# A change to a kernel

A Trainium2 kernel in Tile. Each change is traced through the code before it is run; then its result is given, and at the end why.

## The inputs

From the reference program:

~~~python
kernel_name = 'mk_macaron_d1_jaxref_r4_0ed17a'
~~~

The reference program's inputs, by name, type and shape:

~~~text
L0_attn_x: float32 [4, 1024, 512]
L0_attn_W_in: float32 [2048, 512]
L0_attn_conv_w: float32 [1024, 4]
L0_attn_conv_b: float32 [1024]
L0_attn_Wx: float32 [160, 1024]
L0_attn_dt_ln_w: float32 [128]
L0_attn_b_ln_w: float32 [16]
L0_attn_c_ln_w: float32 [16]
L0_attn_Wdt: float32 [1024, 128]
L0_attn_dt_bias: float32 [1024]
L0_attn_A: float32 [1024, 16]
L0_attn_D: float32 [1024]
L0_attn_Wout: float32 [512, 1024]
L0_ffn_gate_w: float32 [1408, 512]
L0_ffn_up_w: float32 [1408, 512]
L0_ffn_down_w: float32 [512, 1408]
L0_ffn_gate_s: float32 [1408]
L0_ffn_up_s: float32 [1408]
L0_ffn_down_s: float32 [512]
~~~

## The kernel

This version passes the check below.

~~~python
from contextlib import ExitStack
import concourse.bass as bass
import concourse.tile as tile
from concourse import mybir
from concourse.masks import make_identity
from concourse._compat import with_exitstack
F32 = mybir.dt.float32
AF = mybir.ActivationFunctionType
ALU = mybir.AluOpType
PSUM = bass.MemoryType.PSUM
P = 128
B, L, H = 4, 1024, 512
I, N, K, R = 1024, 16, 4, 128
INTER = 1408
EPS = 1e-5
KH = H // P
NI = I // P
NF = INTER // P
T = 256
J = T // P
CPB = L // T
NCS = B * CPB
Q = 32
S = P // Q
NS = N // S
BC = 2 * N
RO = R + BC
HEAD = 10
LEAD = 13
RING = 17
@with_exitstack
def macaron_kernel(ctx: ExitStack, tc: tile.TileContext, a: dict, out: bass.AP):
    nc = tc.nc
    const = ctx.enter_context(tc.tile_pool(name="const", bufs=1))
    small = ctx.enter_context(tc.tile_pool(name="small", bufs=4))
    p1 = ctx.enter_context(tc.tile_pool(name="p1", bufs=1))
    p2 = ctx.enter_context(tc.tile_pool(name="p2", bufs=2))
    p3 = ctx.enter_context(tc.tile_pool(name="p3", bufs=3))
    p4 = ctx.enter_context(tc.tile_pool(name="p4", bufs=4))
    p8 = ctx.enter_context(tc.tile_pool(name="p8", bufs=8))
    ring = ctx.enter_context(tc.tile_pool(name="ring", bufs=RING))
    dram = ctx.enter_context(tc.tile_pool(name="scratch", bufs=1, space=bass.MemoryType.DRAM))
    dram4 = ctx.enter_context(tc.tile_pool(name="scratch4", bufs=4, space=bass.MemoryType.DRAM))
    ps_a = ctx.enter_context(tc.tile_pool(name="ps_a", bufs=4, space=PSUM))
    ps_y = ctx.enter_context(tc.tile_pool(name="ps_y", bufs=1, space=PSUM))
    ps_m = ctx.enter_context(tc.tile_pool(name="ps_m", bufs=3, space=PSUM))
    yps = ps_y.tile([P, 2, T], F32, name="yps")
    ident = const.tile([P, P], F32, name="ident")
    make_identity(nc, ident)
    neg_half = const.tile([P, 4], F32, name="neg_half")
    nc.gpsimd.memset(neg_half, -0.5)
    fold = const.tile([P, Q], F32, name="fold")
    nc.vector.tensor_tensor(fold, ident[:, 0:Q], ident[:, Q : 2 * Q], ALU.add)
    for s in range(2, S):
        nc.vector.tensor_tensor(fold, fold, ident[:, s * Q : (s + 1) * Q], ALU.add)
    gate_s = const.tile([P, NF], F32, name="gate_s")
    up_s = const.tile([P, NF], F32, name="up_s")
    conv_w = const.tile([P, NI, K], F32, name="conv_w")
    conv_b = const.tile([P, NI], F32, name="conv_b")
    dt_b = const.tile([P, NI], F32, name="dt_b")
    d_w = const.tile([P, NI], F32, name="d_w")
    a_w = const.tile([P, NI * S, NS], F32, name="a_w")
    ln_w = const.tile([P, RO], F32, name="ln_w")
    ds2 = const.tile([P, H], F32, name="ds2")
    w_x = const.tile([P, NI, RO], F32, name="w_x")
    w_dt = const.tile([P, I], F32, name="w_dt")
    state = const.tile([P, NI * S, NS], F32, name="state")
    back = const.tile([P, KH, K - 1], F32, name="back")
    def load_small():
        nc.scalar.dma_start(out=gate_s, in_=a["gate_s"])
        nc.scalar.dma_start(out=up_s, in_=a["up_s"])
        for t, n in ((conv_w, "conv_w"), (conv_b, "conv_b"), (dt_b, "dt_bias"), (d_w, "D"), (a_w, "A")):
            nc.scalar.dma_start(out=t, in_=a[n])
        for o, n, m in ((0, "dt_ln_w", R), (R, "b_ln_w", N), (R + N, "c_ln_w", N)):
            nc.scalar.dma_start(out=ln_w[:, o : o + m], in_=a[n].partition_broadcast(P))
        nc.scalar.dma_start(out=ds2, in_=a["down_s"].partition_broadcast(P))
        nc.vector.tensor_scalar(ds2, ds2, 0.5, None, ALU.mult)
    def load(**kw):
        return tc.keep_in_program_order(nc.sync.dma_start(**kw))
    def load_resident():
        load(out=w_x, in_=a["Wx"].rearrange("(k p) o -> p k o", p=P))
        load(out=w_dt, in_=a["Wdt"])
    class Work:
        def __init__(self, cost, vector, emit, blocks=(), until=None):
            self.cost, self.vector, self.emit = cost, vector, emit
            self.blocks, self.until = blocks, until or self
    queue = []
    given, held = {}, {}
    def fetch():
        while queue and sum(map(len, held.values())) < LEAD:
            w = queue[0]
            got = given.setdefault(id(w), [])
            name, it = w.blocks[len(got)]
            t = ring.tile([P, H], F32, tag="w", name=f"w_{name}")
            load(out=t, in_=a[name][it])
            got.append(t)
            held.setdefault(id(w.until), []).append(t)
            if len(got) == len(w.blocks):
                queue.pop(0)
    stores = []
    def store(out, in_):
        stores.append([0, out, in_])
    def write(age=0):
        while stores and stores[0][0] >= age:
            _, out, in_ = stores.pop(0)
            load(out=out, in_=in_)
    def do(w):
        if w.blocks:
            got = given.pop(id(w))
            assert len(got) == len(w.blocks)
            w.emit(got)
        else:
            w.emit()
        held.pop(id(w), None)
        fetch()
        for x in stores:
            x[0] += 1
        write(2)
    NOTHING = Work(0, 0, lambda: None)
    def then(f, *args):
        return Work(0, 0, lambda: f(*args))
    def cols(t):
        return t.rearrange("p (k o) -> p k o", k=KH)
    x1 = [dram.tile([P, H], F32, name=f"x1_{r}") for r in range(B * L // P)]
    x2 = [dram.tile([P, H], F32, name=f"x2_{r}") for r in range(B * L // P)]
    def stats(src, name):
        stt = small.tile([P, nc.vector.BN_STATS_DIM], F32, tag="st", name=f"st{name}")
        mv = small.tile([P, nc.vector.BN_AGGR_DIM], F32, tag="mv", name=f"mv{name}")
        ve = small.tile([P, 1], F32, tag="ve", name=f"ve{name}")
        rs = small.tile([P, 1], F32, tag="rs", name=f"rs{name}")
        nb = small.tile([P, 1], F32, tag="nb", name=f"nb{name}")
        nc.vector.bn_stats(stt, src)
        nc.vector.bn_aggr(mv, stt)
        nc.gpsimd.tensor_scalar(ve, mv[:, 1:2], EPS, None, ALU.add)
        nc.gpsimd.tensor_tensor(rs, ve, neg_half[:, 0:1], ALU.pow)
        nc.gpsimd.tensor_scalar(nb, mv[:, 0:1], rs, -1.0, ALU.mult, ALU.mult)
        xn = p3.tile([P, H], F32, tag="xn", name=f"xn{name}")
        nc.scalar.activation(xn, src, AF.Identity, bias=nb, scale=rs)
        return xn
    def flip(xn, dst, name):
        tp = ps_m.tile([P, KH, P], F32, tag="mm", name=f"tp{name}")
        for k in range(KH):
            nc.tensor.transpose(tp[:, k, :], xn[:, k * P : (k + 1) * P], ident)
        nc.scalar.copy(dst, tp)
    class FFN:
        def __init__(self, name, halves):
            self.name, self.halves = name, halves
            self.n = len(halves) * T
            self.x = {}
        def load(self, h):
            write()
            stage, c = self.halves[h]
            for j in range(J):
                r = c * J + j
                t = self.x[h, j] = p8.tile([P, H], F32, tag="xf", name=f"xf{self.name}_{h}_{j}")
                load(out=t, in_=a["x"][r * P : (r + 1) * P, :] if stage == 1 else x2[r])
        def stats(self, h, j):
            return stats(self.x[h, j], f"f{self.name}_{h}_{j}")
        def flip(self, xn, h, j):
            if not hasattr(self, "xT"):
                self.xT = p1.tile([P, KH, 2 * T], F32, tag="fxT", name=f"fxT{self.name}")
            o = h * T + j * P
            flip(xn, self.xT[:, :, o : o + P], f"f{self.name}_{h}_{j}")
        def product(self, name, it, t):
            o = ps_m.tile([P, 2 * T], F32, tag="mm", name=f"{name}{self.name}_{it}")
            w = cols(t)
            for k in range(KH):
                nc.tensor.matmul(
                    o[:, : self.n], lhsT=w[:, k, :], rhs=self.xT[:, k, : self.n],
                    start=(k == 0), stop=(k == KH - 1),
                )
            return o[:, : self.n]
        def gate(self):
            self.done = 0
            def part(it):
                def emit(w):
                    if it == 0:
                        self.hd = p1.tile([P, NF, 2 * T], F32, tag="hd", name=f"hd{self.name}")
                    gp = self.product("gate_w", it, w[0])
                    nc.scalar.activation(
                        self.hd[:, it, : self.n], gp, AF.Copy, scale=gate_s[:, it : it + 1]
                    )
                    if it % 4 == 3 or it == NF - 1:
                        h = self.hd[:, self.done : it + 1, : self.n]
                        nc.scalar.activation(h, h, AF.Silu)
                        self.done = it + 1
                return Work(KH * self.n, 0, emit, [("gate_w", it)])
            return [part(it) for it in range(NF)]
        def up(self):
            def part(it):
                def emit(w):
                    up = self.product("up_w", it, w[0])
                    h = self.hd[:, it, : self.n]
                    nc.vector.scalar_tensor_tensor(h, up, up_s[:, it : it + 1], h, ALU.mult, ALU.mult)
                return Work(KH * self.n, self.n, emit, [("up_w", it)])
            return [part(it) for it in range(NF)]
        def down(self):
            parts = [(h, j) for h in range(len(self.halves)) for j in range(J)]
            wd = []
            def part(h, j):
                def emit(w=None):
                    wd.extend(w or [])
                    nm = f"{self.name}_{h}_{j}"
                    op = ps_m.tile([P, H], F32, tag="mm", name=f"fo{nm}")
                    o = h * T + j * P
                    for it in range(NF):
                        nc.tensor.matmul(
                            op, lhsT=self.hd[:, it, o : o + P], rhs=wd[it],
                            start=(it == 0), stop=(it == NF - 1),
                        )
                    x = self.x[h, j]
                    tmp = p2.tile([P, H], F32, tag="tmp", name=f"tmp{nm}")
                    nc.vector.tensor_tensor(tmp, op, ds2, ALU.mult)
                    nc.gpsimd.tensor_tensor(x, x, tmp, ALU.add)
                    stage, c = self.halves[h]
                    r = c * J + j
                    store(x1[r] if stage == 1 else out[r * P : (r + 1) * P, :], x)
                return Work(NF * H, H, emit, [("down_w", it) for it in range(NF)] if h + j == 0 else ())
            r = [part(h, j) for h, j in parts]
            r[0].until = r[-1]
            return r
    st = {k: {} for k in range(NCS)}
    def prep_load(k):
        write()
        for j in range(J):
            x = st[k]["xi", j] = p4.tile([P, H], F32, tag="xi", name=f"xi{k}_{j}")
            load(out=x, in_=x1[k * J + j])
    def prep_stats(k, j):
        return stats(st[k]["xi", j], f"m{k}_{j}")
    def prep_flip(k, j, xn):
        if j == 0:
            xnT = st[k]["xnT"] = p1.tile([P, KH, K - 1 + T], F32, tag="xnT", name=f"mxT{k}")
            if k % CPB == 0:
                nc.gpsimd.memset(xnT[:, :, 0 : K - 1], 0.0)
            else:
                nc.gpsimd.tensor_copy(xnT[:, :, 0 : K - 1], back)
        xnT = st[k]["xnT"]
        o = K - 1 + j * P
        flip(xn, xnT[:, :, o : o + P], f"m{k}_{j}")
        if j == J - 1:
            nc.gpsimd.tensor_copy(back, xnT[:, :, T : T + K - 1])
    def prep_conv(k):
        def part(i):
            def emit(w):
                if i == 0:
                    st[k]["u"] = p2.tile([P, NI, T], F32, tag="u", name=f"u{k}")
                u = st[k]["u"]
                hp = ps_m.tile([P, 512], F32, tag="mm", name=f"hp{k}_{i}")
                w = cols(w[0])
                for kk in range(KH):
                    nc.tensor.matmul(
                        hp[:, : K - 1 + T], lhsT=w[:, kk, :], rhs=st[k]["xnT"][:, kk, :],
                        start=(kk == 0), stop=(kk == KH - 1),
                    )
                nc.scalar.activation(
                    u[:, i, :], hp[:, 0:T], AF.Identity,
                    bias=conv_b[:, i : i + 1], scale=conv_w[:, i, 0:1],
                )
                for q in range(1, K):
                    nc.vector.scalar_tensor_tensor(
                        u[:, i, :], hp[:, q : q + T], conv_w[:, i, q : q + 1], u[:, i, :],
                        ALU.mult, ALU.add,
                    )
                if i == NI - 1:
                    nc.scalar.activation(u, u, AF.Silu)
            return Work(KH * T, 3 * T, emit, [("W_in", i)])
        return [part(i) for i in range(NI)]
    def prep_params(k):
        d = st[k]
        sn = [None] * J
        parts = ((0, R), (R, N), (R + N, N))
        def product(j):
            def emit():
                if j == 0:
                    d["sp"] = ps_m.tile([P, J, T], F32, tag="mm", name=f"sp{k}")
                sp = d["sp"]
                nm = f"{k}_{j}"
                c = slice(j * P, (j + 1) * P)
                for i in range(NI):
                    nc.tensor.matmul(
                        sp[:, j, :RO], lhsT=d["u"][:, i, c], rhs=w_x[:, i, :],
                        start=(i == 0), stop=(i == NI - 1),
                    )
                sq = p1.tile([P, RO], F32, tag="sq", name=f"sq{nm}")
                ss = small.tile([P, 3], F32, tag="ss", name=f"ss{nm}")
                rr = small.tile([P, 3], F32, tag="rr", name=f"rr{nm}")
                for q, (o, m) in enumerate(parts):
                    nc.scalar.activation(
                        sq[:, o : o + m], sp[:, j, o : o + m], AF.Square, accum_out=ss[:, q : q + 1]
                    )
                nc.gpsimd.tensor_scalar(ss[:, 0:1], ss[:, 0:1], 1.0 / R, EPS, ALU.mult, ALU.add)
                nc.gpsimd.tensor_scalar(ss[:, 1:3], ss[:, 1:3], 1.0 / N, EPS, ALU.mult, ALU.add)
                nc.gpsimd.tensor_tensor(rr, ss, neg_half[:, 0:3], ALU.pow)
                sn[j] = p2.tile([P, RO], F32, tag="sn", name=f"sn{nm}")
                for q, (o, m) in enumerate(parts):
                    nc.vector.scalar_tensor_tensor(
                        sn[j][:, o : o + m], sp[:, j, o : o + m], rr[:, q : q + 1], ln_w[:, o : o + m],
                        ALU.mult, ALU.mult,
                    )
            return Work(NI * RO, H, emit)
        def turn():
            tsT = d["tsT"] = p1.tile([P, T], F32, tag="tsT", name=f"tsT{k}")
            bcT = p1.tile([BC, T], F32, tag="bcT", name=f"bcT{k}")
            t1 = ps_m.tile([P, 2, T], F32, tag="mm", name=f"t1{k}")
            for j in range(J):
                c = slice(j * P, (j + 1) * P)
                nc.tensor.transpose(t1[:, 0, c], sn[j][:, 0:R], ident)
                nc.tensor.transpose(t1[0:BC, 1, c], sn[j][:, R:RO], ident)
            nc.vector.tensor_copy(tsT, t1[:, 0, :])
            nc.vector.tensor_copy(bcT, t1[0:BC, 1, :])
            row = dram4.tile([BC // S, S, T], F32, tag="bcd", name=f"bcd{k}")
            load(out=row.rearrange("g s t -> (g s) t"), in_=bcT)
            bc = d["bc"] = p2.tile([P, BC // S, T], F32, tag="bc", name=f"bc{k}")
            for s in range(S):
                load(
                    out=bc[s * Q : (s + 1) * Q],
                    in_=row[:, s, :].unsqueeze(0).to_broadcast([Q, BC // S, T]),
                )
            d["ready"] = True
        return [product(j) for j in range(J)] + [NOTHING, Work(2 * J * P, H, turn)]
    def head(k, i):
        d = st[k]
        nm = f"{k}_{i}"
        dp = ps_m.tile([P, 2, T], F32, tag="mm", name=f"dp{nm}")
        z = p1.tile([P, 2, T], F32, tag="z", name=f"z{nm}")
        e = p1.tile([P, 2, T], F32, tag="e", name=f"e{nm}")
        lg = p1.tile([P, 2, T], F32, tag="lg", name=f"lg{nm}")
        dd = p2.tile([P, 2, 2, T], F32, tag="dd", name=f"dd{nm}")
        de = dd[:, :, 0, :]
        for q in range(2):
            nc.tensor.matmul(
                dp[:, q, :], lhsT=w_dt[:, (i + q) * P : (i + q + 1) * P], rhs=d["tsT"],
                start=True, stop=True,
            )
        for q in range(2):
            nc.scalar.activation(z[:, q, :], dp[:, q, :], AF.Abs, bias=dt_b[:, i + q : i + q + 1])
            nc.scalar.activation(dd[:, q, 0, :], dp[:, q, :], AF.Relu, bias=dt_b[:, i + q : i + q + 1])
        nc.scalar.activation(z, z, AF.Exp, scale=-1.0)
        nc.scalar.activation(lg, z, AF.Ln, bias=1.0)
        nc.vector.tensor_scalar(e, z, 1.0, 1.0, ALU.add, ALU.subtract)
        nc.gpsimd.tensor_tensor(e, e, z, ALU.subtract)
        nc.gpsimd.tensor_tensor(lg, lg, e, ALU.subtract)
        nc.gpsimd.tensor_tensor(de, de, lg, ALU.add)
        nc.gpsimd.tensor_tensor(dd[:, :, 1, :], de, d["u"][:, i : i + 2, :], ALU.mult)
        d["dd", i] = dd[:, 0]
        d["dd", i + 1] = dd[:, 1]
    def rows(k, i):
        row = st[k]["row", i] = dram4.tile([S, Q, 2 * T], F32, tag="row", name=f"row{k}_{i}")
        load(out=row.rearrange("j p t -> (j p) t"), in_=st[k]["dd", i].rearrange("p a t -> p (a t)"))
    def spread(k, i):
        rep = st[k]["rep", i] = p2.tile([P, S, 2, T], F32, tag="rep", name=f"rep{k}_{i}")
        for s in range(S):
            load(
                out=rep[s * Q : (s + 1) * Q].rearrange("p j a t -> p j (a t)"),
                in_=st[k]["row", i].rearrange("j p t -> p j t"),
            )
    def gate(k):
        def part(i):
            def emit(w):
                if i == 0:
                    st[k]["g"] = p1.tile([P, NI, T], F32, tag="g", name=f"g{k}")
                g = st[k]["g"]
                gp = ps_m.tile([P, 512], F32, tag="mm", name=f"gp{k}_{i}")
                w = cols(w[0])
                for kk in range(KH):
                    nc.tensor.matmul(
                        gp[:, :T], lhsT=w[:, kk, :], rhs=st[k]["xnT"][:, kk, K - 1 :],
                        start=(kk == 0), stop=(kk == KH - 1),
                    )
                nc.scalar.copy(g[:, i, :], gp[:, :T])
                if i == NI - 1:
                    nc.scalar.activation(g, g, AF.Silu)
            return Work(KH * T, 0, emit, [("W_in", NI + i)])
        return [part(i) for i in range(NI)]
    def unit(k, i, g):
        d = st[k]
        rep = d["rep", i]
        first, last = k % CPB == 0, k % CPB == CPB - 1
        nm = f"{k}_{i}_{g}"
        b0 = i * S
        if g == 0:
            d["yp"] = yps[:, i % 2, :]
        yp = d["yp"]
        pr = p2.tile([P, S, T], F32, tag="pr", name=f"pr{nm}")
        for h in range(0, S, 2):
            hs = slice(h, h + 2)
            da = ps_a.tile([P, 2, T], F32, tag="da", name=f"da{nm}_{h}")
            sb = p4.tile([P, 2, T], F32, tag="sb", name=f"sb{nm}_{h}")
            for j in range(2):
                nc.scalar.activation(
                    da[:, j, :], rep[:, h + j, 0, :], AF.Exp, scale=a_w[:, b0 + h + j, g : g + 1]
                )
            nc.gpsimd.tensor_tensor(
                sb, rep[:, hs, 1, :], d["bc"][:, g : g + 1, :].to_broadcast([P, 2, T]), ALU.mult
            )
            for j in range(2):
                nc.vector.tensor_tensor_scan(
                    da[:, j, :], da[:, j, :], sb[:, j, :],
                    0.0 if first else state[:, b0 + h + j, g : g + 1], ALU.mult, ALU.add,
                )
            if not last:
                nc.scalar.copy(state[:, b0 + h : b0 + h + 2, g : g + 1], da[:, :, T - 1 : T])
            nc.vector.tensor_tensor(
                pr[:, hs, :], da, d["bc"][:, NS + g : NS + g + 1, :].to_broadcast([P, 2, T]), ALU.mult
            )
        for j in range(S):
            nc.tensor.matmul(
                yp[j * Q : (j + 1) * Q, :], lhsT=fold, rhs=pr[:, j, :],
                start=(g == 0), stop=(g == NS - 1),
            )
        if g == NS - 1:
            u = d["u"][:, i, :]
            nc.vector.scalar_tensor_tensor(u, u, d_w[:, i : i + 1], yp, ALU.mult, ALU.add)
    def gated(k, i):
        u = st[k]["u"][:, i, :]
        nc.gpsimd.tensor_tensor(u, u, st[k]["g"][:, i, :], ALU.mult)
    def tail_load(k):
        write()
        for j in range(J):
            x = st[k]["xo", j] = p4.tile([P, H], F32, tag="xi", name=f"xo{k}_{j}")
            load(out=x, in_=x1[k * J + j])
    def tail(k):
        wo = []
        def part(j):
            def emit(w=None):
                wo.extend(w or [])
                x = st[k]["xo", j]
                op = ps_m.tile([P, H], F32, tag="mm", name=f"op{k}_{j}")
                for i in range(NI):
                    nc.tensor.matmul(
                        op, lhsT=st[k]["u"][:, i, j * P : (j + 1) * P], rhs=wo[i],
                        start=(i == 0), stop=(i == NI - 1),
                    )
                nc.vector.tensor_tensor(x, x, op, ALU.add)
                store(x2[k * J + j], x)
            return Work(NI * H, H, emit, [("Wout", i) for i in range(NI)] if j == 0 else ())
        r = [part(j) for j in range(J)]
        r[0].until = r[-1]
        return r
    def weave(xs, by):
        r = []
        for n, w in enumerate(xs):
            r.append(w)
            r += by[n : n + 1]
        return r, by[len(xs) :]
    def flips(f, prep, halves=None):
        seq = []
        if f:
            seq = [(h, j) for h in (range(len(f.halves)) if halves is None else halves) for j in range(J)]
        if prep is not None:
            seq += [(None, j) for j in range(J)]
        xn = {}
        def begin(n):
            if n < len(seq):
                h, j = seq[n]
                xn[n] = prep_stats(prep, j) if h is None else f.stats(h, j)
        def start():
            begin(0)
            begin(1)
        def part(n):
            def emit():
                h, j = seq[n]
                if h is None:
                    prep_flip(prep, j, xn[n])
                else:
                    f.flip(xn[n], h, j)
                begin(n + 2)
            return Work(KH * P, H if n + 2 < len(seq) else 0, emit)
        return [Work(0, 2 * H, start)] + [part(n) for n in range(len(seq))]
    beside = {0: [(1, 1), (1, 2)]}
    for k in range(1, NCS):
        beside[k] = ([(1, k + 2)] if k + 2 < NCS else []) + ([(2, k - 2)] if k >= 2 else [])
    beside[NCS - 2].append((2, NCS - 3))
    beside[NCS - 1] = [(2, NCS - 2)]
    ffn = {k: FFN(k, beside[k]) for k in range(NCS)}
    def late(k):
        return k >= NCS - 2
    def before(k):
        f = ffn[k]
        for h in range(len(f.halves)):
            if not (late(k) and h == len(f.halves) - 1):
                f.load(h)
    def background(k):
        f = ffn[k]
        if k == 0:
            down, turn, params = f.down(), flips(None, 1), prep_params(1)
            ready[k] = params[-1]
            return (
                gate_0[7:] + f.up() + down[:J] + [then(prep_load, 1), turn[0]]
                + weave(down[J:], turn[1:])[0] + [then(before, 1)]
                + weave(prep_conv(1), last(0, []))[0] + [NOTHING] + params
            )
        prep = k + 1 if k + 1 < NCS else None
        gates, out_of = gate(k), tail(k - 1)
        turn = flips(None, prep) if prep is not None else []
        conv = params = []
        if prep is not None:
            conv, params = prep_conv(prep), prep_params(prep)
            ready[k] = params[-1]
        parts = [then(tail_load, k - 1)]
        if prep is not None:
            parts.append(then(prep_load, k + 1))
        if late(k):
            parts += [out_of[0], out_of[1], then(f.load, len(f.halves) - 1)]
            own = flips(f, None, [len(f.halves) - 1])
            parts += [gates[0], own[0], gates[1], gates[2], own[1], gates[3], own[2]]
            p = turn + gates[4:]
        else:
            parts += turn[:1]
            p = gates + turn[1:] + out_of
        p = p + conv
        p = [p[n : n + 2] for n in range(0, len(p), 2)] + [[NOTHING]] * 3 + [[w] for w in params]
        tiles = f.gate() + f.up()
        for n, w in enumerate(tiles):
            parts.append(w)
            for q in p[n : n + 1]:
                parts += q
            if n == NF and k + 1 < NCS:
                parts.append(then(before, k + 1))
        return parts + last(k, f.down())
    def last(k, down):
        if k + 1 == NCS:
            return down
        f = ffn[k + 1]
        turn = flips(f, None, range(len(f.halves) - late(k + 1)))
        return weave(down, turn)[0] + turn[len(down) :]
    ready = {}
    start = FFN("p", [(1, 0)])
    down, gate_0 = start.down(), ffn[0].gate()
    turn_f, turn_m = flips(ffn[0], None), flips(None, 0)
    front = flips(start, None) + start.gate() + [then(load_resident)] + start.up()
    front += [down[0], turn_f[0], down[1], then(prep_load, 0)] + turn_f[1:] + [gate_0[0], gate_0[1]]
    front += [turn_m[0], gate_0[2]] + turn_m[1:] + weave(prep_conv(0), gate(0))[0]
    front += weave(gate_0[3:7], prep_params(0))[0]
    beside_scan = [background(k) for k in range(NCS)]
    end = FFN("e", [(2, NCS - 1)])
    back_end = [then(tail_load, NCS - 1)] + tail(NCS - 1) + [then(end.load, 0)]
    back_end += flips(end, None) + end.gate() + end.up() + end.down()
    for w in front + [w for b in beside_scan for w in b] + back_end:
        if w.blocks:
            queue.append(w)
    start.load(0)
    load_small()
    fetch()
    ffn[0].load(0)
    ffn[0].load(1)
    for w in front:
        do(w)
    head(0, 0)
    for i in range(2):
        rows(0, i)
        spread(0, i)
    head(0, 2)
    units = NI * NS
    unit_t, unit_v = 3 * T // 2, S * 3 * T
    for k in range(NCS):
        more = k + 1 < NCS
        parts, n, done, vector = list(beside_scan[k]), 0, 0, 0
        total = sum(w.cost for w in parts) + units * unit_t
        total_v = sum(w.vector for w in parts) + units * unit_v
        upto = parts.index(ready[k]) + 1 if more else 0
        length = len(parts)
        def step():
            w = parts.pop(0)
            do(w)
            return w.cost, w.vector
        def ahead(tiles):
            return k + (i + tiles) // NI, (i + tiles) % NI
        for i in range(NI):
            for g in range(NS):
                unit(k, i, g)
                n += 1
                done, vector = done + unit_t, vector + unit_v
                while parts and (
                    done * total_v < vector * total
                    or (length - len(parts)) * (units - HEAD) < upto * min(n, units - HEAD)
                ):
                    c, v = step()
                    done, vector = done + c, vector + v
                k2, i2 = ahead(2)
                if i % 2 == 0 and g == 1 and k2 < NCS:
                    rows(k2, i2)
                    rows(k2, i2 + 1)
                k2, i2 = ahead(3)
                if i % 2 == 1 and g == 1 and k2 < NCS:
                    while more and i2 == 0 and ready[k] in parts:
                        c, v = step()
                        done, vector = done + c, vector + v
                    head(k2, i2)
            k2, i2 = ahead(2)
            if k2 < NCS:
                spread(k2, i2)
            if i >= 4:
                gated(k, i - 4)
        for i in range(NI - 4, NI):
            gated(k, i)
        for w in parts:
            do(w)
    for w in back_end:
        do(w)
    write()
def _blocks(w):
    o, h = w.shape
    return w.reshape(o // P, P, h // P, P).transpose(0, 3, 2, 1)
def _columns(v):
    v = v.reshape(-1, P, *v.shape[1:])
    return v.swapaxes(0, 1)
def _scan_blocks(v):
    v = v.reshape(I // Q, Q, NS, S)
    return v.transpose(3, 1, 0, 2).reshape(P, I // Q, NS)
_LAYOUTS = {
    "x": ("L0_attn_x", lambda v: v.reshape(B * L, H)),
    "W_in": ("L0_attn_W_in", _blocks),
    "conv_w": ("L0_attn_conv_w", _columns),
    "conv_b": ("L0_attn_conv_b", _columns),
    "Wx": ("L0_attn_Wx", lambda v: v.T),
    "dt_ln_w": ("L0_attn_dt_ln_w", lambda v: v),
    "b_ln_w": ("L0_attn_b_ln_w", lambda v: v),
    "c_ln_w": ("L0_attn_c_ln_w", lambda v: v),
    "Wdt": ("L0_attn_Wdt", lambda v: v.T),
    "dt_bias": ("L0_attn_dt_bias", _columns),
    "A": ("L0_attn_A", _scan_blocks),
    "D": ("L0_attn_D", _columns),
    "Wout": ("L0_attn_Wout", lambda v: v.T.reshape(NI, P, H)),
    "gate_w": ("L0_ffn_gate_w", _blocks),
    "up_w": ("L0_ffn_up_w", _blocks),
    "down_w": ("L0_ffn_down_w", lambda v: v.T.reshape(NF, P, H)),
    "gate_s": ("L0_ffn_gate_s", _columns),
    "up_s": ("L0_ffn_up_s", _columns),
    "down_s": ("L0_ffn_down_s", lambda v: v),
}
def kernel(**inputs):
    import numpy as np
    import concourse.bacc as bacc
    from concourse.bass_utils import run_bass_kernel_spmd
    nc = bacc.Bacc("TRN2", target_bir_lowering=False, num_devices=1)
    arrays, aps = {}, {}
    for name, (given, layout) in _LAYOUTS.items():
        v = np.ascontiguousarray(layout(np.asarray(inputs[given])))
        arrays[f"in_{name}_dram"] = v
        aps[name] = nc.dram_tensor(f"in_{name}_dram", v.shape, mybir.dt.from_np(v.dtype), kind="ExternalInput").ap()
    out = nc.dram_tensor("out_0_dram", (B * L, H), F32, kind="ExternalOutput").ap()
    with tile.TileContext(nc) as tc:
        macaron_kernel(tc, aps, out)
    r = run_bass_kernel_spmd(nc, [arrays], core_ids=[0])
    return r.results[0]["out_0_dram"].reshape(B, L, H)
~~~

## The check

Each version is built for the chip and then run in the instruction-level simulator with its race detector on. The run must end, and the outputs must be finite and agree with the reference within bounds. A version can fail by a data race, a semaphore race, a deadlock, NaN or inf, wrong values, a read of memory that it has not written, or a refusal by the build. The simulator fills memory that was never written with NaN and refuses most reads of bytes that still belong to an earlier tile. Tile gives a tile its slot at its first write; tiles of one tag take their slots in the order in which the code first writes them, while other ready work may be reordered; a deadlock over slots is found when the kernel is built.

## Change 1, to the kernel above

~~~diff
--- before.py
+++ after.py
@@ -27,7 +27,7 @@
 RO = R + BC
 HEAD = 10
 LEAD = 13
-RING = 17
+RING = 15
 @with_exitstack
 def macaron_kernel(ctx: ExitStack, tc: tile.TileContext, a: dict, out: bass.AP):
     nc = tc.nc
@@ -337,7 +337,7 @@
             nc.scalar.activation(dd[:, q, 0, :], dp[:, q, :], AF.Relu, bias=dt_b[:, i + q : i + q + 1])
         nc.scalar.activation(z, z, AF.Exp, scale=-1.0)
         nc.scalar.activation(lg, z, AF.Ln, bias=1.0)
-        nc.vector.tensor_scalar(e, z, 1.0, 1.0, ALU.add, ALU.subtract)
+        nc.gpsimd.tensor_scalar(e, z, 1.0, 1.0, ALU.add, ALU.subtract)
         nc.gpsimd.tensor_tensor(e, e, z, ALU.subtract)
         nc.gpsimd.tensor_tensor(lg, lg, e, ALU.subtract)
         nc.gpsimd.tensor_tensor(de, de, lg, ALU.add)
@@ -381,7 +381,7 @@
         if g == 0:
             d["yp"] = yps[:, i % 2, :]
         yp = d["yp"]
-        pr = p2.tile([P, S, T], F32, tag="pr", name=f"pr{nm}")
+        pr = p3.tile([P, S, T], F32, tag="pr", name=f"pr{nm}")
         for h in range(0, S, 2):
             hs = slice(h, h + 2)
             da = ps_a.tile([P, 2, T], F32, tag="da", name=f"da{nm}_{h}")
@@ -403,13 +403,17 @@
             nc.vector.tensor_tensor(
                 pr[:, hs, :], da, d["bc"][:, NS + g : NS + g + 1, :].to_broadcast([P, 2, T]), ALU.mult
             )
+        summed.append((k, i, g, yp, pr))
+    summed = []
+    def add_up():
+        k, i, g, yp, pr = summed.pop(0)
         for j in range(S):
             nc.tensor.matmul(
                 yp[j * Q : (j + 1) * Q, :], lhsT=fold, rhs=pr[:, j, :],
                 start=(g == 0), stop=(g == NS - 1),
             )
         if g == NS - 1:
-            u = d["u"][:, i, :]
+            u = st[k]["u"][:, i, :]
             nc.vector.scalar_tensor_tensor(u, u, d_w[:, i : i + 1], yp, ALU.mult, ALU.add)
     def gated(k, i):
         u = st[k]["u"][:, i, :]
@@ -488,7 +492,7 @@
             return (
                 gate_0[7:] + f.up() + down[:J] + [then(prep_load, 1), turn[0]]
                 + weave(down[J:], turn[1:])[0] + [then(before, 1)]
-                + weave(prep_conv(1), last(0, []))[0] + [NOTHING] + params
+                + weave(prep_conv(1), flips(ffn[1], None))[0] + [NOTHING] + params
             )
         prep = k + 1 if k + 1 < NCS else None
         gates, out_of = gate(k), tail(k - 1)
@@ -510,6 +514,9 @@
             p = gates + turn[1:] + out_of
         p = p + conv
         p = [p[n : n + 2] for n in range(0, len(p), 2)] + [[NOTHING]] * 3 + [[w] for w in params]
+        turn = []
+        if k + 1 < NCS:
+            turn = flips(ffn[k + 1], None, range(len(ffn[k + 1].halves) - late(k + 1)))
         tiles = f.gate() + f.up()
         for n, w in enumerate(tiles):
             parts.append(w)
@@ -517,13 +524,10 @@
                 parts += q
             if n == NF and k + 1 < NCS:
                 parts.append(then(before, k + 1))
-        return parts + last(k, f.down())
-    def last(k, down):
-        if k + 1 == NCS:
-            return down
-        f = ffn[k + 1]
-        turn = flips(f, None, range(len(f.halves) - late(k + 1)))
-        return weave(down, turn)[0] + turn[len(down) :]
+            if n == len(tiles) - 2:
+                parts += turn[:1]
+        w, turn = weave(turn[1:2] + f.down(), [NOTHING] + turn[2:])
+        return parts + w + turn
     ready = {}
     start = FFN("p", [(1, 0)])
     down, gate_0 = start.down(), ffn[0].gate()
@@ -569,6 +573,8 @@
         for i in range(NI):
             for g in range(NS):
                 unit(k, i, g)
+                if len(summed) > 1:
+                    add_up()
                 n += 1
                 done, vector = done + unit_t, vector + unit_v
                 while parts and (
@@ -592,6 +598,7 @@
                 spread(k2, i2)
             if i >= 4:
                 gated(k, i - 4)
+        add_up()
         for i in range(NI - 4, NI):
             gated(k, i)
         for w in parts:
~~~

### Trace

1. The hunks in order.
 - `RING = 15`: slots of tag `w` in pool `ring`, 2048 bytes each per partition.
 - `head`: the `tensor_scalar` that writes `e` moves from vector to gpsimd.
 - `unit`: tag `pr` goes from `p2` to `p3`. The fold matmuls and the final `u` update move into `add_up`, fed by `summed`.
 - `background(0)`: `last(0, [])` becomes `flips(ffn[1], None)`.
 - `background(k)`: a new `turn` for `ffn[k + 1]`. Its start is placed at `n == len(tiles) - 2`, its first flip before `f.down()`, the others woven in. `last` is removed.
 - Main loop: `add_up()` when `len(summed) > 1`, and once after the `i` loop.

2. Space. `pr` is 4*256*4 = 4096 bytes per slot, and one slot is added. The ring loses 2*2048 = 4096 bytes. Net growth is zero. PSUM pools are untouched at 4+1+3 = 8 banks.

3. Can 15 ring slots lock the in-order sync loads? `fetch` loads while `sum(map(len, held.values())) < LEAD`, so at most 13 tiles are held. Were reuse rotating, the span from oldest held to newest would also matter, since releases out of order could stretch it. Groups held over several works are `down` (11 blocks until `r[-1]`) and `tail` (8 until `r[-1]`).
 - In a non-late `p`, 8 gates and 2 flips put `out_of` at indices 10 and 11, one pair, hence adjacent. In the late case they are adjacent by construction.
 - Between `down` parts stand only flips, `NOTHING` or `then(...)`, none with blocks, in the new weave too.
 So the held tiles are contiguous, at most 13 long, and the load of tile n needs tile n-15, whose readers are already emitted. 15 suffices.

4. Does `down[0]` get all its blocks? `do` asserts `len(got) == len(w.blocks)`. After the last up part is popped nothing else is held ahead, and 11 < 13, so `fetch` completes the group. The added first flip before it has no blocks. The queue is built from the same lists that are executed, so the orders agree.

5. `e` on gpsimd. `z` and `e` are SBUF tiles from `p1`, F32, with immediates 1.0 and 1.0. The Trainium skill's PSUM page bars GpSimd only from PSUM, and no operand is there. The kernel already issues two-op `nc.gpsimd.tensor_scalar`. Could the value change? `(z+1)-1` feeds a compensation of rounding size only. The next readers of `e` are gpsimd instructions on the same partitions, with Tile's dependency on `e`. This closes.

6. `summed` by hand, k=0.
 - unit(0,0,0): length 1, no add.
 - unit(0,0,1): length 2, adds (0,0).
 - unit(0,1,0): adds (0,3), then updates `u[:, 0]`.
 - unit(0,7,3): adds (7,2), one entry left.
 - The `add_up()` after the loop adds (7,3), list empty.
 The next k starts empty again. The tuple carries its own `yp`, so resetting `d["yp"]` in unit(i+1,0) does not divert group i. `st[k]["u"]` uses the popped k. `summed` is bound before any `unit` call.

7. `pr` lifetime. When unit n writes its `pr`, `pr` n-1 awaits its matmuls and n-2 was consumed after unit n-1. Two are live against three slots.

8. `yps`. Its shape [P,2,256] F32 is one 2 KiB bank. The skill's PSUM page says a starting matmul clears the written bits of the whole bank in its quadrants, so interleaved groups would be spoilt. `summed.pop(0)` keeps program order: group i has its g=3 matmuls before group i+1 has g=0. Each j writes its own quadrant, so one j's start does not clear another's. The vector read of half i%2 is emitted before the next group's first matmul, and Tile serializes same-bank accesses of different engines. Half i%2 is rewritten only by group i+2, long after its read.

9. Late `u` updates. Who reads `u[:, i]`?
 - `head(k, i)` wants the unmodified value: it is emitted three tiles ahead, before any update of i.
 - `gated(k, i-4)` at the end of i=4 reads tile 0, updated after unit(1,0).
 - The trailing `gated` calls for 4..7 need tile 7, and `add_up()` stands just before them.
 - `tail(k)` is in background k+1, after all of these.
 Slot reuse: `u{k+1}` is first written in `prep_conv`, placed after `out_of` of k-1. In the late lists `out_of` also precedes. Both `p2` slots are safe.

10. background(0). `last(0, [])` with empty `down` gave `turn` whole, with `late(1)` false, that is `flips(f, None, range(1))`. `ffn[1].halves` is [(1,3)], one half, so `flips(ffn[1], None)` is the same list of three works.

11. The new `turn` in k≥1. Is the old `turn` lost? `p` is already built from it before `turn = []`. Sizes for k=2: `turn` = start, p0..p3. xs = [p0, d0..d3], by = [NOTHING, p1, p2, p3] gives p0, NOTHING, d0, p1, d1, p2, d2, p3, d3. For k=1, `down` has two parts: p0, NOTHING, d0, p1, d1, p2, and the rest [p3] is appended. For k=13: start, p0, p1, last half excluded by `late(14)`. For k=14: `ffn[15]` has one half, range(0), only a start whose `begin` calls do nothing. For k=15: `turn` is empty. Nothing is dropped or doubled.

12. Does `start` read loaded tiles? `then(before, k + 1)` is at n=11 and `turn[:1]` at n=20, so `self.x[h, j]` exists. Its stage 2 half (2,k-1) reads `x2` stored by `tail(k-1)` at n=5, with `write()` at the head of `FFN.load`.

13. `fxT` has one slot. Would p0 write the new `xT` while `up` of k still needs the old one? The start at n=20 runs stats only, and p0 comes after all 22 tiles, so every `product` reader precedes it. `down` reads `self.hd`, not `xT`. `hd` of k+1 is first written after the last `down`.

14. `xn`, three slots. The prep flips end at n=4, or early in the late lists. `p` is exhausted by n=16, so nothing takes `xn` between n=20 and p0. Each flip starts another `stats` only after using its own, so two are live. The `mm` slots: `sp` spans the two products as before, and params at n=13..16 do not meet the added flips.

15. Pacing. `ready[k]` is still in `parts`, and the step before `head(k2, 0)` at i=5, g=1 still drains to it. The moved flips lie behind it, so `tsT` and `bc` arrive as needed.

16. Weighing. In program order, the slots followed above are released before their successors' first writes, so no slot cycle appears among them, and every operand has a writer before its reader. The riskiest new access is the delayed accumulation into the single `yps` bank with its delayed read. It is closed by `k, i, g, yp, pr = summed.pop(0)` in order, together with the `add_up()` ahead of the last `gated` calls. The `fxT` reuse is closed by `weave(turn[1:2] + f.down(), ...)` standing after all tiles. The forecast is that the version passes.

Verdict before the run: it passes the check (chance of passing: 93 in 100).

### Result

The version passed the check.

## Why change 1 passed

A near version read memory that it had not written, or went out of bounds:

~~~text
RuntimeError: Attempt to read data for sbuf tensor fxT2_3474 (id: 566) accessed memory that's potentially conflicting with
  - fxT0_532 (line 161, id: 104)
~~~

From that version to this one:

~~~diff
--- before.py
+++ after.py
@@ -527,5 +527,6 @@
             if n == len(tiles) - 2:
                 parts += turn[:1]
-        return parts + weave(turn[1:2] + f.down(), [NOTHING] + turn[2:])[0]
+        w, turn = weave(turn[1:2] + f.down(), [NOTHING] + turn[2:])
+        return parts + w + turn
     ready = {}
     start = FFN("p", [(1, 0)])
~~~

The place that could most easily break is the fill of the one-slot `fxT` at k=1, where the `down` list is short. `beside[1]` holds only `(1, 3)`, so `f.down()` has two parts, while `ffn[2]` has two halves and `turn` has five works. `weave` takes `by[n : n + 1]` once per element of `xs` and returns the rest. Here `xs` is p0, d0, d1 and `by` is NOTHING, p1, p2, p3, so p3 is left over. `return parts + w + turn` emits it.

The near version kept only `[0]` of the pair, so p3, the flip of half 1, j=1, never ran. It writes columns 256+128=384 to 511 of `fxT2`. `product` reads `self.xT[:, k, : self.n]`, 512 columns. FFN 1 filled only 256 columns, so those bytes were last written by `fxT0`, which had two halves. The message names exactly this pair: reading `fxT2` met `fxT0`.

The kernel before the change was covered by `+ turn[len(down) :]`. The rule, that the remainder of `weave` must be emitted, comes from the code. The delayed fold sums hold as well: `summed.pop(0)` keeps the groups in `yps` in order, and the `add_up()` after the `i` loop precedes the last `gated` calls.

On a chip. No chip run of this version is shown, and a pass in the simulator leaves that open.

The trace in hindsight. Step 11 decided it: it worked k=1 by hand and found that "the rest [p3] is appended", which is precisely what the near version lost. Step 13 adds that p0 comes after all 22 tiles, so the slot is free for the next `xT`. Step 16 ranks the delayed `yps` sums as the riskiest access and names the placement in `fxT`, but not the leftover. The pass settles, for the simulator, the doubts on 15 ring slots, the later `u` updates and the gpsimd `tensor_scalar`; no step rested on left-out lines.

To carry over. When a change interleaves two work lists with a helper that returns a remainder, count both lists at each trip where the inner one can be longer than the outer one, and check that the remainder is emitted before the buffer it fills is read.
